# A change to a kernel

A Trainium2 kernel in raw Bass. Each change is traced through the code before it is run; then its result is given, and at the end why.

## The inputs

The reference program's inputs, by name, type and shape:

~~~text
x: float32 [2, 1024, 2048]
ctx_4096: float32 [2, 2048, 2048]
g_xattn: float32 [1]
g_ffn: float32 [1]
L0_xattn_x1_scale: float32 [1]
L0_xattn_x1_zp: float32 [1]
L0_xattn_x2_scale: float32 [1]
L0_xattn_x2_zp: float32 [1]
L0_ffn_A: float32 [4, 16, 2048]
L0_ffn_B: float32 [4, 2048, 16]
L0_ffn_Wr: float32 [4, 2048]
~~~

## The kernel

This version passes the check below. Parts that the changes do not touch are left out, as marked.

~~~python
from contextlib import ExitStack
import concourse.bass as bass
import concourse.mybir as mybir
ALU = mybir.AluOpType
ACT = mybir.ActivationFunctionType
AX = mybir.AxisListType
F32 = mybir.dt.float32
F32R = mybir.dt.float32r
BF16 = mybir.dt.bfloat16
F16 = mybir.dt.float16
I32 = mybir.dt.int32
P = 128
BANK = 512
HALF = 1024
ROUND = 1.5 * 2.0 ** 23
QMAX = 255.0
EPS = 1e-5
LORA_SCALE = 4.0
STAGES = 4
def build(nc, x, ctx_in, g_xattn, g_ffn, s1, z1, s2, z2, lora_a, lora_b, router, out):
    B, M, D = x.shape
    K, N = ctx_in.shape[1:]
    E, R, _ = lora_a.shape
    ER = E * R
    J = ER + E
    KT, NB = K // P, N // BANK
    TILES = B * M // P
    PER_B = M // P
    HALVES = 2 * KT
    Q = HALVES // PER_B
    HK = HALF // P
# ... lines 32 to 35 left out
    with ExitStack() as stack:
        def sb(name, shape, dt):
            return stack.enter_context(nc.sbuf_tensor(name, shape, dt))
        def sem(name):
            return stack.enter_context(nc.semaphore(name))
        q2 = sb("q2", [P, B, KT, N], F16)
        ctx_stage = sb("ctx_stage", [P, STAGES, HALF], F32)
        xt = sb("xt", [P, 2, D], F32)
        x1 = sb("x1", [P, 2, D], F32)
        q1T = sb("q1T", [P, 2, KT, P], F16)
        lora_bT = sb("lora_bT", [P, N], F32R)
        a_parts = sb("a_parts", [P, KT, 3, J], BF16)
# ... lines 48 to 54 left out
        ident_f = sb("ident_f", [P, P], F32)
# ... lines 56 to 69 left out
        par = small(6)
# ... lines 71 to 79 left out
        gain = small(2)
# ... lines 81 to 92 left out
        before = small(E, E)
# ... lines 94 to 106 left out
        def bank(name):
            return stack.enter_context(nc.psum_tensor(name, [P, BANK], F32))
        ps_main = [bank("ps_main0"), bank("ps_main1")]
        ps_turn = [bank("ps_turn0"), bank("ps_turn1")]
        ps_mid = bank("ps_mid")
        ps_gate = bank("ps_gate")
        ps_delta = [bank("ps_delta0"), bank("ps_delta1")]
        par_loaded, a_loaded, b_loaded = sem("par_loaded"), sem("a_loaded"), sem("b_loaded")
        x_loaded = [sem("x_loaded0"), sem("x_loaded1")]
        ctx_loaded = [sem(f"ctx_loaded{q}") for q in range(STAGES)]
        out_stored = [sem(f"out_stored{n}") for n in range(NB)]
        ident_zero, ident_ready, masks_ready = sem("ident_zero"), sem("ident_ready"), sem("masks_ready")
        par_step, consts_ready, tanh_done = sem("par_step"), sem("consts_ready"), sem("tanh_done")
        a_turned, a_split, a_step = sem("a_turned"), sem("a_split"), sem("a_step")
        b_spread, b_turned, b_split, b_step = sem("b_spread"), sem("b_turned"), sem("b_split"), sem("b_step")
        ctx_scaled, ctx_rounded = sem("ctx_scaled"), sem("ctx_rounded")
        ctx_even, ctx_odd = sem("ctx_even"), sem("ctx_odd")
        ctx2_coded = sem("ctx2_coded")
# ... lines 125 to 127 left out
        q1_turned, q1T_ready = sem("q1_turned"), sem("q1T_ready")
        main_done, x1_ready = sem("main_done"), sem("x1_ready")
# ... lines 130 to 140 left out
        def upto(b, i, per, extra):
            return per * b + extra + (i * (2 * per) if not isinstance(i, int) else 0)
        def wait(eng, s, b, i, per, extra):
            if isinstance(i, int) and per * b + extra <= 0:
                return
            eng.wait_ge(s, upto(b, i, per, extra))
        def wait_half(eng, s, b, i, n, unit=16):
            eng.wait_ge(s, unit * (b // 2 + n) + (i * unit if not isinstance(i, int) else 0))
        def slots(eng, body):
            for b in range(3):
                body(b, 0)
            with eng.Fori(0, (PER_B - 4) // 2) as i:
                body(3, i)
                body(4, i)
            body(PER_B - 1, 0)
            with eng.Fori(0, (PER_B - 2) // 2) as i:
                body(PER_B, i)
                body(PER_B + 1, i)
            body(TILES - 2, 0)
            body(TILES - 1, 0)
        def batch(b):
            return 0 if b < PER_B else 1
        def cols(n):
            return slice(n * BANK, (n + 1) * BANK)
        def half(h):
            return slice(h * HALF, (h + 1) * HALF)
        def as16(ps, dt):
            return ps[:, :].bitcast(dt)
        a_raw = x1[:, 0, :]
        b_raw = x1[:, 1, 0:HALF].rearrange("p (e c r) -> p e c r", e=E, r=R)
        b_twice = x1[:, 1, HALF:D].rearrange("p (c d e r) -> p c d e r", d=2, e=E, r=R)
        b_flat = x1[:, 1, HALF:D].rearrange("p (c j) -> p c j", j=P)
        b_cols = lora_bT[:, :].rearrange("q (p c) -> q c p", c=KT)
        NC8 = HALF // P
        @block.sync
        def _(sp):
            for n, v in enumerate((s1, s2, z1, z2, g_xattn, g_ffn)):
                sp.dma_start(par[:, n:n + 1], v.unsqueeze(0).to_broadcast([P, 1])).then_inc(par_loaded, 16)
            def load_x(b, i):
                if b >= 2:
                    wait(sp, x1_ready, b, i, NB, -NB)
                rows = bass.ts(b, P) if isinstance(i, int) else bass.ts(i * 2 + b, P)
                sp.dma_start(xt[:, b % 2, :], x_rows[rows, :]).then_inc(x_loaded[b % 2], 16)
            def load_ctx(row, h, q):
                sp.dma_start(ctx_stage[:, q, :], ctx_rows[row, half(h)]).then_inc(ctx_loaded[q], 16)
            load_x(0, 0)
            for j in range(HALVES):
                if j >= STAGES:
                    sp.wait_ge(ctx_even if j % 2 == 0 else ctx_odd, (j - STAGES) // 2 + 1)
                load_ctx(bass.ts(j // 2, P), j % 2, j % STAGES)
                if j == 3:
                    sp.dma_start(a_raw[0:ER, :], lora_a.rearrange("e r f -> (e r) f")).then_inc(a_loaded, 16)
                    sp.dma_start(a_raw[ER:J, :], router).then_inc(a_loaded, 16)
                    sp.dma_start(x1[:, 1, 0:HALF].rearrange("p (e c) -> p e c", e=E),
                                 lora_b.rearrange("e (p c) r -> p e (c r)", c=KT)).then_inc(b_loaded, 16)
            def slot(b, i):
                if b < TILES - 1:
                    load_x(b + 1, i)
                if b < PER_B:
                    for q in range(Q):
                        if b == 0:
                            sp.wait_ge(ctx_even if q % 2 == 0 else ctx_odd, (HALVES - Q) // 2 + q // 2 + 1)
                        wait(sp, ctx2_coded, b, i, Q, q + 1 - Q)
                        row = (HALVES + Q * b + q) // 2
                        rows = bass.ts(row, P) if isinstance(i, int) else bass.ts(i * Q + row, P)
                        load_ctx(rows, q % 2, q)
                if b >= 2:
                    store_out(b - 2, i, (2, 3))
                if b >= 1:
                    store_out(b - 1, i, (0, 1))
            def store_out(b, i, banks):
                rows = bass.ts(b, P) if isinstance(i, int) else bass.ts(i * 2 + b, P)
                for n in banks:
                    wait(sp, out_ready, b, i, NB, n + 1)
                    sp.dma_start(out_rows[rows, cols(n)], x1[:, b % 2, cols(n)]).then_inc(out_stored[n], 16)
            slots(sp, slot)
            store_out(TILES - 2, 0, (2, 3))
            store_out(TILES - 1, 0, range(NB))
            for n in range(NB):
                sp.wait_ge(out_stored[n], 16 * TILES)
        @block.gpsimd
        def _(pool):
            nc.gpsimd.memset(ident_h[:, :], 0.0).then_inc(ident_zero, 1)
            nc.gpsimd.memset(ident_f[:, :], 0.0).then_inc(ident_zero, 1)
            nc.gpsimd.memset(before[:, :, :], 1.0).then_inc(ident_zero, 1)
            nc.gpsimd.memset(half_neg[:, :], -0.5).then_inc(masks_ready, 1)
            pool.wait_ge(ident_zero, 3)
            for m in (ident_h, ident_f):
                nc.gpsimd.affine_select(out=m[:, :], in_=m[:, :], compare_op=ALU.not_equal, fill=1.0, base=0,
                                        pattern=[[-1, P]], channel_multiplier=1).then_inc(ident_ready, 1)
            nc.gpsimd.affine_select(out=before[:, :, :], in_=before[:, :, :], compare_op=ALU.is_gt, fill=0.0, base=0,
                                    pattern=[[1, E], [-1, E]], channel_multiplier=0).then_inc(masks_ready, 1)
            pool.wait_ge(masks_ready, 2)
            pool.wait_ge(consts_ready, 1)
            def power_x(b, i):
                wait(pool, x_var_ready, b, i, 1, 1)
                nc.gpsimd.tensor_tensor(x_rstd[:, :], x_var[:, :], half_neg[:, :], ALU.pow).then_inc(x_rstd_ready, 1)
            def power_h(b, i):
                wait(pool, h_var_ready, b, i, 1, 1)
                nc.gpsimd.tensor_tensor(h_rstd[:, :], h_var[:, :], half_neg[:, :], ALU.pow).then_inc(h_rstd_ready, 1)
            def code_x(b, i, h):
                wait(pool, x_rounded, b, i, 2, h + 1)
                wait(pool, q1_turned, b, i, 2, h)
                pool.sem_inc(pool_waited, 1)
                nc.gpsimd.tensor_scalar(q1[:, :], w1[:, :], neg_centre[:, 0:1], 1.0, ALU.add, ALU.mult).then_inc(x_coded, 1)
            def low_part(b, i, h):
                wait(pool, h2_ready, b, i, 2, h + 1)
                wait(pool, h_hi_ready, b, i, 2, h + 1)
                wait(pool, lo_turned, b, i, 2, h - 1)
                nc.gpsimd.tensor_tensor(h_lo[:, h, :], h2[:, :], h_hi[:, h, :], ALU.subtract).then_inc(h_lo_ready, 1)
            for j in range(1, HALVES, 2):
                pool.wait_ge(ctx_rounded, j + 1)
                nc.gpsimd.tensor_scalar(q2[:, 0, j // 2, half(1)], ctx_stage[:, j % STAGES, :], neg_centre[:, 1:2], 1.0,
                                        ALU.add, ALU.mult).then_inc(ctx_odd, 1)
                if j == 9:
                    power_x(0, 0)
                if j == 11:
                    code_x(0, 0, 0)
                if j == 13:
                    code_x(0, 0, 1)
            def slot(b, i):
                if b >= 1:
                    power_h(b - 1, i)
                if b < TILES - 1:
                    power_x(b + 1, i)
                if b >= 1:
                    low_part(b - 1, i, 0)
                    low_part(b - 1, i, 1)
                for h in range(2):
                    if b < TILES - 1:
                        code_x(b + 1, i, h)
            slots(pool, slot)
            power_h(TILES - 1, 0)
            for h in range(2):
                low_part(TILES - 1, 0, h)
        @block.scalar
        def _(act):
            act.wait_ge(par_loaded, 96)
            nc.scalar.activation(gates_raw[:, :], par[:, 4:6], ACT.Tanh).then_inc(tanh_done, 1)
            act.wait_ge(consts_ready, 1)
            def scale_ctx(b, i, q, n):
                wait(act, ctx_loaded[q], b, i, 16, 16 * n)
                nc.scalar.activation(ctx_stage[:, q, :], ctx_stage[:, q, :], ACT.Relu,
                                     bias=par[:, 3:4], scale=inv_s[:, 1:2]).then_inc(ctx_scaled, 1)
            def scale_x(b, i, h):
                wait(act, q_scale_ready, b, i, 1, 1)
                wait(act, x_coded, b, i, 2, h)
                nc.scalar.activation(w1[:, :], xt[:, b % 2, half(h)], ACT.Relu,
                                     bias=q_scale[:, 1:2], scale=q_scale[:, 0:1]).then_inc(x_scaled, 1)
            def copy_q1T(b, i, h):
                wait(act, q1_turned, b, i, 2, h + 1)
                nc.scalar.copy(q1T[:, b % 2, h * HK:(h + 1) * HK, :],
                               as16(ps_turn[h], F16).rearrange("p (k m) -> p k m", m=P)).then_inc(q1T_ready, 1)
            def high_part(b, i, h):
                wait(act, h_bias_ready, b, i, 1, 1)
                wait(act, hi_turned, b, i, 2, h - 1)
                nc.scalar.activation(h_hi[:, h, :], x1[:, b % 2, half(h)], ACT.Identity,
                                     bias=h_bias[:, :], scale=h_rstd[:, :]).then_inc(h_hi_ready, 1)
            def normal_half(b, i, h):
                wait(act, h_lo_ready, b, i, 2, h)
                nc.scalar.activation(h2[:, :], x1[:, b % 2, half(h)], ACT.Identity,
                                     bias=h_bias[:, :], scale=h_rstd[:, :]).then_inc(h2_ready, 1)
            def copy_hiT(b, i, h):
                wait(act, hi_turned, b, i, 2, h + 1)
                wait(act, lo_used, b, i, 2, h - 1)
                nc.scalar.copy(hT[:, h, :, :],
                               as16(ps_turn[h], F16).rearrange("p (k m) -> p k m", m=P)).then_inc(hiT_ready, 1)
            def gate_exp(b, i):
                wait(act, shifted_ready, b, i, 1, 1)
                nc.scalar.activation(expd[:, :], shifted[:, :], ACT.Exp).then_inc(exp_done, 1)
            for j in range(HALVES):
                scale_ctx(0, 0, j % STAGES, j // STAGES + 1)
                if j == 12:
                    scale_x(0, 0, 0)
                if j == 15:
                    scale_x(0, 0, 1)
                if j in (20, 21):
                    copy_q1T(0, 0, j - 20)
            def slot(b, i):
                def ctx_half(q):
                    if b < PER_B:
                        scale_ctx(b, i, q, HALVES // STAGES + 1)
                ctx_half(0)
                if b >= 1:
                    high_part(b - 1, i, 0)
                    normal_half(b - 1, i, 0)
                    high_part(b - 1, i, 1)
                ctx_half(1)
                if b >= 1:
                    normal_half(b - 1, i, 1)
                    copy_hiT(b - 1, i, 0)
                    copy_hiT(b - 1, i, 1)
                for h in range(2):
                    if b < TILES - 1:
                        scale_x(b + 1, i, h)
                    ctx_half(2 + h)
                if b < TILES - 1:
                    copy_q1T(b + 1, i, 0)
                    copy_q1T(b + 1, i, 1)
                if b >= 1:
                    gate_exp(b - 1, i)
            slots(act, slot)
            t = TILES - 1
            high_part(t, 0, 0)
            normal_half(t, 0, 0)
# ... lines 346 to 350 left out
        @block.tensor
        def _(pe):
            flag = pe.alloc_register("rest_flag_reg")
            pe.wait_ge(ident_ready, 2)
            pe.wait_ge(a_loaded, 32)
            for g in range(KT // 4):
                if g >= 2:
                    pe.wait_ge(a_split, g - 1)
                for k in range(4 * g, 4 * g + 4):
                    c = (k % 4) * J
                    mm = pe.transpose(ps_main[g % 2][:, c:c + J], a_raw[0:J, k * P:(k + 1) * P], ident_f[0:J, 0:J])
                mm.then_inc(a_turned, 1)
            pe.wait_ge(consts_ready, 1)
            pe.reg_load(flag, rest_any[0:1, 0:1])
            def turn_q1(b, i, h):
                wait(pe, x_coded, b, i, 2, h + 1)
                wait(pe, loT_ready, b, i, 2, h - 3)
                for k in range(HK):
                    mm = pe.transpose(as16(ps_turn[h], F16)[:, k * P:(k + 1) * P], q1[:, k * P:(k + 1) * P], ident_h[:, :])
                mm.then_inc(q1_turned, 1)
            def rests(b, n, acc):
                r1 = [rest_part[:, c, 0:1].to_broadcast([P, P]) for c in range(3)]
                r2 = [rest_part[:, c, 1:2].to_broadcast([P, BANK]) for c in range(3)]
                for k in range(KT):
                    for c in range(3):
                        pe.matmul(acc[:, :], r1[c], q2[:, batch(b), k, cols(n)], start=False, stop=False)
                        pe.matmul(acc[:, :], q1T[:, b % 2, k, :], r2[c], start=False, stop=False)
                        for c2 in range(3):
                            pe.matmul(acc[:, :], r1[c], r2[c2], start=False, stop=False)
            def main(b, i, n):
                acc = ps_main[n % 2]
                wait(pe, q1T_ready, b, i, 2, 2)
                wait(pe, x1_ready, b, i, NB, n - 1)
                if b == 0:
                    pe.wait_ge(a_split, KT // 4)
                for k in range(KT):
                    if b == 0 and n == 0:
                        pe.wait_ge(ctx_even, k + 1)
                        pe.wait_ge(ctx_odd, k + 1)
                    if b == PER_B and n == 0 and k == 0:
                        pe.wait_ge(ctx2_coded, HALVES)
                    if k == KT - 1:
                        with pe.If_ne(flag, 0):
                            rests(b, n, acc)
                    mm = pe.matmul(acc[:, :], q1T[:, b % 2, k, :], q2[:, batch(b), k, cols(n)],
                                   start=(k == 0), stop=(k == KT - 1))
                mm.then_inc(main_done, 1)
            def turn_h(b, i, h, src, ready, turned, free, per, extra):
                wait(pe, ready, b, i, 2, h + 1)
                wait(pe, free, b, i, per, extra)
                for k in range(HK):
                    mm = pe.transpose(as16(ps_turn[h], F16)[:, k * P:(k + 1) * P], src[:, h, k * P:(k + 1) * P], ident_h[:, :])
                mm.then_inc(turned, 1)
            def turn_hi(b, i, h):
                if b == TILES - 1:
# ... lines 406 to 408 left out
            def turn_lo(b, i, h):
                turn_h(b, i, h, h_lo, h_lo_ready, lo_turned, hiT_ready, 2, 1 + h)
            def mid_hi(b, i, h):
                wait(pe, hiT_ready, b, i, 2, h + 1)
                if h == 0:
                    wait(pe, mids_read, b, i, 1, 0)
                for k in range(HK):
                    kk = h * HK + k
                    mm = pe.matmul(ps_mid[:, 0:3 * J], hT[:, h, k, :], a_parts[:, kk, :, :].rearrange("p c j -> p (c j)"),
                                   start=(kk == 0), stop=False)
                mm.then_inc(hi_used, 1)
            def mid_lo(b, i, h):
                wait(pe, loT_ready, b, i, 2, h + 1)
                for k in range(HK):
                    kk = h * HK + k
                    mm = pe.matmul(ps_mid[:, J:3 * J], hT[:, h, k, :], a_parts[:, kk, 0:2, :].rearrange("p c j -> p (c j)"),
                                   start=False, stop=(kk == KT - 1))
                mm.then_inc(lo_used, 1)
                if h == 1:
                    mm_last = mm
                return mm
            def turn_gate(b, i):
                wait(pe, gated_ready, b, i, 1, 1)
                wait(pe, gT_ready, b, i, 1, 0)
                pe.transpose(ps_gate[:, 0:P], gated[:, :, :, :].rearrange("p d e r -> p (d e r)"),
                             ident_f[:, :]).then_inc(gate_turned, 1)
            def delta(b, i, n):
                acc = ps_delta[n % 2]
                wait(pe, gT_ready, b, i, 1, 1)
                wait(pe, out_ready, b, i, NB, n - 1)
                if b == 0:
                    pe.wait_ge(b_split, KT // 4)
                pe.matmul(acc[:, :], gT_hi[:, :], lora_bT[:, cols(n)], start=True, stop=False)
                pe.matmul(acc[:, :], gT_lo[:, :], lora_bT[:, cols(n)], start=False, stop=True).then_inc(delta_done, 1)
            turn_q1(0, 0, 0)
            turn_q1(0, 0, 1)
            for g in range(KT // 4):
                pe.wait_ge(b_spread, g // 2 + 1)
                if g >= 2:
                    pe.wait_ge(b_split, g - 1)
                for c in range(4 * g, 4 * g + 4):
                    mm = pe.transpose(ps_delta[g % 2][:, (c % 4) * P:(c % 4 + 1) * P], b_flat[:, c % NC8, :], ident_f[:, :])
                mm.then_inc(b_turned, 1)
            def slot(b, i):
                main(b, i, 0)
                if b >= 2:
                    delta(b - 2, i, 2)
                    delta(b - 2, i, 3)
                main(b, i, 1)
                if b >= 1:
                    turn_hi(b - 1, i, 0)
                    turn_hi(b - 1, i, 1)
                main(b, i, 2)
                if b >= 1:
                    mid_hi(b - 1, i, 0)
                    mid_hi(b - 1, i, 1)
                    turn_lo(b - 1, i, 0)
                    turn_lo(b - 1, i, 1)
                if b < TILES - 1:
                    turn_q1(b + 1, i, 0)
                    turn_q1(b + 1, i, 1)
                if b >= 1:
                    mid_lo(b - 1, i, 0)
                    mid_lo(b - 1, i, 1)
                main(b, i, 3)
                if b >= 1:
                    turn_gate(b - 1, i)
                    delta(b - 1, i, 0)
                    delta(b - 1, i, 1)
            slots(pe, slot)
# ... lines 479 to 492 left out
        GATE_STEPS = 9
        @block.vector
        def _(dve):
# ... lines 496 to 506 left out
            dve.wait_ge(par_step, 7)
            nc.vector.tensor_tensor(rest_tmp[:, :], rest[:, :], rest_part[:, 0, :], ALU.subtract).then_inc(par_step, 1)
            nc.vector.tensor_reduce(rest_any[:, :], rest_flag[:, :], AX.X, ALU.max).then_inc(par_step, 1)
            dve.wait_ge(par_step, 9)
            nc.vector.tensor_copy(rest_part[:, 1, :], rest_tmp[:, :]).then_inc(par_step, 1)
            dve.wait_ge(par_step, 10)
            nc.vector.tensor_tensor(rest_part[:, 2, :], rest_tmp[:, :], rest_part[:, 1, :], ALU.subtract).then_inc(par_step, 1)
            dve.wait_ge(par_step, 11)
            dve.wait_ge(tanh_done, 1)
            nc.vector.tensor_scalar(gain[:, 0:1], gates_raw[:, 0:1], par[:, 0:1], par[:, 1:2], ALU.mult, ALU.mult).then_inc(par_step, 1)
            nc.vector.tensor_scalar(gain[:, 1:2], gates_raw[:, 1:2], LORA_SCALE, None, ALU.mult).then_inc(par_step, 1)
            dve.wait_ge(par_step, 13)
            nc.vector.memset(x_stats[:, :, :], 0.0).then_inc(consts_ready, 1)
            def split_a(g):
                src = ps_main[g % 2][:, 0:4 * J].rearrange("p (k j) -> p k j", j=J)
                tmp = h2[:, 0:4 * J].rearrange("p (k j) -> p k j", j=J)
                ks = slice(4 * g, 4 * g + 4)
                dve.wait_ge(a_turned, g + 1)
                nc.vector.tensor_copy(a_parts[:, ks, 0, :], src).then_inc(a_step, 1)
                dve.wait_ge(a_step, 3 * g + 1)
                nc.vector.tensor_tensor(tmp, src, a_parts[:, ks, 0, :], ALU.subtract).then_inc(a_step, 1)
                dve.wait_ge(a_step, 3 * g + 2)
                nc.vector.tensor_copy(a_parts[:, ks, 1, :], tmp).then_inc(a_step, 1)
                dve.wait_ge(a_step, 3 * g + 3)
                nc.vector.tensor_tensor(a_parts[:, ks, 2, :], tmp, a_parts[:, ks, 1, :], ALU.subtract).then_inc(a_split, 1)
            def spread_b(r):
                if r == 0:
                    dve.wait_ge(b_loaded, 16)
                else:
                    dve.wait_ge(b_turned, 2)
                for d in range(2):
                    for e in range(E):
                        mv = nc.vector.tensor_copy(b_twice[:, :, d, e, :], b_raw[:, e, r * NC8:(r + 1) * NC8, :])
                mv.then_inc(b_spread, 1)
            def split_b(g):
                src = ps_delta[g % 2][:, :].rearrange("q (c p) -> q c p", p=P)
                tmp = h2[:, 0:BANK].rearrange("q (c p) -> q c p", p=P)
                cs = slice(4 * g, 4 * g + 4)
                dve.wait_ge(b_turned, g + 1)
                if g:
                    dve.wait_ge(b_split, g)
                nc.vector.tensor_copy(b_cols[0:ER, cs, :], src[0:ER]).then_inc(b_step, 1)
                nc.vector.tensor_copy(tmp[ER:P].bitcast(F32R), src[ER:P]).then_inc(b_step, 1)
                dve.wait_ge(b_step, 2 * g + 2)
                nc.vector.tensor_tensor(b_cols[ER:P, cs, :], src[ER:P], tmp[ER:P], ALU.subtract).then_inc(b_split, 1)
            def round_ctx(b, i, q, extra):
                wait(dve, ctx_scaled, b, i, Q, extra)
                nc.vector.tensor_scalar(ctx_stage[:, q, :], ctx_stage[:, q, :], QMAX, ROUND, ALU.min, ALU.add).then_inc(ctx_rounded, 1)
            def code_ctx(batch_of, k, q, coded):
                nc.vector.tensor_scalar(q2[:, batch_of, k, half(q % 2)], ctx_stage[:, q, :], neg_centre[:, 1:2], None,
                                        ALU.add).then_inc(coded, 1)
            def stats_x(b, i):
                wait_half(dve, x_loaded[b % 2], b, i, 1)
                for n in range(NB):
                    nc.vector.bn_stats(x_stats[:, n, :], xt[:, b % 2, cols(n)]).then_inc(x_stat_step, 1)
                wait(dve, x_stat_step, b, i, NB + 1, NB)
                dve.sem_inc(dve_waited, 1)
                nc.vector.bn_aggr(x_mv[:, :], x_stats[:, :, :].rearrange("p n s -> p (n s)")).then_inc(x_stat_step, 1)
                wait(dve, x_stat_step, b, i, NB + 1, NB + 1)
                nc.vector.tensor_scalar(x_var[:, :], x_mv[:, 1:2], EPS, None, ALU.add).then_inc(x_var_ready, 1)
            def scale_of_x(b, i):
                wait(dve, x_rstd_ready, b, i, 1, 1)
                wait(dve, x_scaled, b, i, 2, 0)
                nc.vector.tensor_scalar(q_scale[:, 0:1], x_rstd[:, :], inv_s[:, 0:1], None, ALU.mult).then_inc(q_step, 1)
                nc.vector.tensor_scalar(q_neg[:, :], x_rstd[:, :], inv_s[:, 0:1], -1.0, ALU.mult, ALU.mult).then_inc(q_step, 1)
                wait(dve, q_step, b, i, 2, 2)
                nc.vector.tensor_scalar(q_scale[:, 1:2], x_mv[:, 0:1], q_neg[:, :], par[:, 2:3], ALU.mult, ALU.add).then_inc(q_scale_ready, 1)
            def round_x(b, i, h):
                wait(dve, x_scaled, b, i, 2, h + 1)
                nc.vector.tensor_scalar(w1[:, :], w1[:, :], QMAX, ROUND, ALU.min, ALU.add).then_inc(x_rounded, 1)
            def add_main(b, i, n):
                wait(dve, main_done, b, i, NB, n + 1)
                wait(dve, out_stored[n], b, i, 16, -16)
                nc.vector.scalar_tensor_tensor(out=x1[:, b % 2, cols(n)], in0=ps_main[n % 2][:, :], scalar=gain[:, 0:1],
                                               in1=xt[:, b % 2, cols(n)], op0=ALU.mult, op1=ALU.add).then_inc(x1_ready, 1)
            def stats_h(b, i, n):
                wait(dve, x1_ready, b, i, NB, n + 1)
                nc.vector.bn_stats(h_stats[:, n, :], x1[:, b % 2, cols(n)]).then_inc(h_stat_step, 1)
            def var_h(b, i):
                wait(dve, h_stat_step, b, i, NB + 1, NB)
                dve.sem_inc(dve_waited, 1)
                nc.vector.bn_aggr(h_mv[:, :], h_stats[:, :, :].rearrange("p n s -> p (n s)")).then_inc(h_stat_step, 1)
                wait(dve, h_stat_step, b, i, NB + 1, NB + 1)
                nc.vector.tensor_scalar(h_var[:, :], h_mv[:, 1:2], EPS, None, ALU.add).then_inc(h_var_ready, 1)
            def bias_h(b, i):
                wait(dve, h_rstd_ready, b, i, 1, 1)
                nc.vector.tensor_scalar(h_bias[:, :], h_mv[:, 0:1], h_rstd[:, :], -1.0, ALU.mult, ALU.mult).then_inc(h_bias_ready, 1)
            def copy_loT(b, i, h):
                wait(dve, lo_turned, b, i, 2, h + 1)
                wait(dve, hi_used, b, i, 2, h + 1)
                nc.vector.tensor_copy(hT[:, h, :, :],
                                      as16(ps_turn[h], F16).rearrange("p (k m) -> p k m", m=P)).then_inc(loT_ready, 1)
            def gating(b, i):
                def step(n):
                    wait(dve, gate_step, b, i, GATE_STEPS, n)
# ... lines 602 to 628 left out
                nc.vector.tensor_tensor(gated[:, :, :, :],
                                        mids[:, 0:ER].rearrange("p (e r) -> p e r", r=R).unsqueeze(1).to_broadcast([P, 2, E, R]),
                                        gate[:, :].unsqueeze(1).unsqueeze(3).to_broadcast([P, 2, E, R]), ALU.mult).then_inc(gated_ready, 1)
            def split_gate(b, i):
                wait(dve, gate_turned, b, i, 1, 1)
                wait(dve, delta_done, b, i, NB, 0)
                nc.vector.tensor_copy(gT_hi[:, :], ps_gate[:, 0:P]).then_inc(gT_step, 1)
                wait(dve, gT_step, b, i, 1, 1)
                nc.vector.tensor_tensor(gT_lo[:, :], ps_gate[:, 0:P], gT_hi[:, :].bitcast(F32), ALU.subtract).then_inc(gT_ready, 1)
            def add_delta(b, i, n):
                wait(dve, delta_done, b, i, NB, n + 1)
                nc.vector.tensor_tensor(x1[:, b % 2, cols(n)], ps_delta[n % 2][:, :], x1[:, b % 2, cols(n)],
                                        ALU.add).then_inc(out_ready, 1)
            for j in range(HALVES):
                round_ctx(0, 0, j % STAGES, j + 1)
                if j % 2 == 0:
                    dve.wait_ge(ctx_rounded, j + 1)
                    code_ctx(0, j // 2, j % STAGES, ctx_even)
                if j == 5:
                    stats_x(0, 0)
                if j == 9:
                    scale_of_x(0, 0)
                if j == 12:
                    round_x(0, 0, 0)
                if j == 15:
                    round_x(0, 0, 1)
                if j in (16, 18, 20, 22):
                    split_a((j - 16) // 2)
                if j == 23:
                    spread_b(0)
                if j in (24, 25):
                    split_b(j - 24)
                if j == 26:
                    spread_b(1)
                if j in (28, 29):
                    split_b(j - 26)
            def slot(b, i):
                def ctx_half(q):
                    if b < PER_B:
                        k = (Q * b + q) // 2
                        round_ctx(b, i, q, HALVES + q + 1)
                        wait(dve, ctx_rounded, b, i, Q, HALVES + q + 1)
                        code_ctx(1, k if isinstance(i, int) else i * Q + k, q, ctx2_coded)
                if b >= 1:
                    bias_h(b - 1, i)
                ctx_half(0)
                if b < TILES - 1:
                    stats_x(b + 1, i)
                ctx_half(1)
                add_main(b, i, 0)
                if b >= 2:
                    add_delta(b - 2, i, 2)
                    add_delta(b - 2, i, 3)
                stats_h(b, i, 0)
                if b < TILES - 1:
                    scale_of_x(b + 1, i)
                add_main(b, i, 1)
                stats_h(b, i, 1)
                for h in range(2):
                    if b < TILES - 1:
                        round_x(b + 1, i, h)
                    ctx_half(2 + h)
                add_main(b, i, 2)
                stats_h(b, i, 2)
                if b >= 1:
                    copy_loT(b - 1, i, 0)
                    copy_loT(b - 1, i, 1)
                    gating(b - 1, i)
                add_main(b, i, 3)
                if b >= 1:
                    split_gate(b - 1, i)
                stats_h(b, i, 3)
                var_h(b, i)
                if b >= 1:
                    add_delta(b - 1, i, 0)
                    add_delta(b - 1, i, 1)
            slots(dve, slot)
# ... lines 706 to 715 left out
_INS = ["x", "ctx_4096", "g_xattn", "g_ffn", "L0_xattn_x1_scale", "L0_xattn_x1_zp", "L0_xattn_x2_scale",
        "L0_xattn_x2_zp", "L0_ffn_A", "L0_ffn_B", "L0_ffn_Wr"]
def kernel(**inputs):
# ... lines 719 to 723 left out
    for name in _INS:
        a = np.ascontiguousarray(inputs[name])
        arrays[f"in_{name}"] = a
        args.append(nc.dram_tensor(f"in_{name}", a.shape, mybir.dt.from_np(a.dtype), kind="ExternalInput").ap())
    shape = inputs["x"].shape
    out = nc.dram_tensor("out_x", shape, F32, kind="ExternalOutput").ap()
# ... lines 730 to 733 left out
~~~

## The check

Each version is built for the chip and then run in the instruction-level simulator with its race detector on. The run must end, and the outputs must be finite and agree with the reference within bounds. A version can fail by a data race, a semaphore race, a deadlock, NaN or inf, wrong values, a read of memory that it has not written, or a refusal by the build. The simulator fills memory that was never written with NaN and refuses most reads of bytes that still belong to an earlier tile.

## Change 1, to the kernel above

~~~diff
--- before.py
+++ after.py
@@ -111,14 +111,16 @@
         ps_mid = bank("ps_mid")
         ps_gate = bank("ps_gate")
         ps_delta = [bank("ps_delta0"), bank("ps_delta1")]
+        ps_first = ps_main + ps_delta
+        ps_small = [ps_mid, ps_gate]
         par_loaded, a_loaded, b_loaded = sem("par_loaded"), sem("a_loaded"), sem("b_loaded")
         x_loaded = [sem("x_loaded0"), sem("x_loaded1")]
         ctx_loaded = [sem(f"ctx_loaded{q}") for q in range(STAGES)]
         out_stored = [sem(f"out_stored{n}") for n in range(NB)]
         ident_zero, ident_ready, masks_ready = sem("ident_zero"), sem("ident_ready"), sem("masks_ready")
         par_step, consts_ready, tanh_done = sem("par_step"), sem("consts_ready"), sem("tanh_done")
-        a_turned, a_split, a_step = sem("a_turned"), sem("a_split"), sem("a_step")
-        b_spread, b_turned, b_split, b_step = sem("b_spread"), sem("b_turned"), sem("b_split"), sem("b_step")
+        weights_turned, weights_split = sem("weights_turned"), sem("weights_split")
+        a_step, b_spread, b_step = sem("a_step"), sem("b_spread"), sem("b_step")
         ctx_scaled, ctx_rounded = sem("ctx_scaled"), sem("ctx_rounded")
         ctx_even, ctx_odd = sem("ctx_even"), sem("ctx_odd")
         ctx2_coded = sem("ctx2_coded")
@@ -174,8 +176,6 @@
         NC8 = HALF // P
         @block.sync
         def _(sp):
-            for n, v in enumerate((s1, s2, z1, z2, g_xattn, g_ffn)):
-                sp.dma_start(par[:, n:n + 1], v.unsqueeze(0).to_broadcast([P, 1])).then_inc(par_loaded, 16)
             def load_x(b, i):
                 if b >= 2:
                     wait(sp, x1_ready, b, i, NB, -NB)
@@ -184,7 +184,9 @@
             def load_ctx(row, h, q):
                 sp.dma_start(ctx_stage[:, q, :], ctx_rows[row, half(h)]).then_inc(ctx_loaded[q], 16)
             load_x(0, 0)
-            for j in range(HALVES):
+            for n, v in enumerate((s1, s2, z1, z2, g_xattn, g_ffn)):
+                sp.dma_start(par[:, n:n + 1], v.unsqueeze(0).to_broadcast([P, 1])).then_inc(par_loaded, 16)
+            for j in range(HALVES + Q):
                 if j >= STAGES:
                     sp.wait_ge(ctx_even if j % 2 == 0 else ctx_odd, (j - STAGES) // 2 + 1)
                 load_ctx(bass.ts(j // 2, P), j % 2, j % STAGES)
@@ -193,19 +195,19 @@
                     sp.dma_start(a_raw[ER:J, :], router).then_inc(a_loaded, 16)
                     sp.dma_start(x1[:, 1, 0:HALF].rearrange("p (e c) -> p e c", e=E),
                                  lora_b.rearrange("e (p c) r -> p e (c r)", c=KT)).then_inc(b_loaded, 16)
+                if j == 7:
+                    load_x(1, 0)
             def slot(b, i):
-                if b < TILES - 1:
+                if 1 <= b < TILES - 1:
                     load_x(b + 1, i)
-                if b < PER_B:
+                if b >= 2:
+                    store_out(b - 2, i, (2, 3))
+                if b < PER_B - 1:
                     for q in range(Q):
-                        if b == 0:
-                            sp.wait_ge(ctx_even if q % 2 == 0 else ctx_odd, (HALVES - Q) // 2 + q // 2 + 1)
-                        wait(sp, ctx2_coded, b, i, Q, q + 1 - Q)
-                        row = (HALVES + Q * b + q) // 2
+                        wait(sp, ctx2_coded, b, i, Q, q + 1)
+                        row = (HALVES + Q * (b + 1) + q) // 2
                         rows = bass.ts(row, P) if isinstance(i, int) else bass.ts(i * Q + row, P)
                         load_ctx(rows, q % 2, q)
-                if b >= 2:
-                    store_out(b - 2, i, (2, 3))
                 if b >= 1:
                     store_out(b - 1, i, (0, 1))
             def store_out(b, i, banks):
@@ -248,27 +250,26 @@
                 wait(pool, h_hi_ready, b, i, 2, h + 1)
                 wait(pool, lo_turned, b, i, 2, h - 1)
                 nc.gpsimd.tensor_tensor(h_lo[:, h, :], h2[:, :], h_hi[:, h, :], ALU.subtract).then_inc(h_lo_ready, 1)
+            power_x(0, 0)
             for j in range(1, HALVES, 2):
                 pool.wait_ge(ctx_rounded, j + 1)
                 nc.gpsimd.tensor_scalar(q2[:, 0, j // 2, half(1)], ctx_stage[:, j % STAGES, :], neg_centre[:, 1:2], 1.0,
                                         ALU.add, ALU.mult).then_inc(ctx_odd, 1)
-                if j == 9:
-                    power_x(0, 0)
-                if j == 11:
-                    code_x(0, 0, 0)
+                if j in (1, 5):
+                    code_x(0, 0, j // 4)
                 if j == 13:
-                    code_x(0, 0, 1)
+                    power_x(1, 0)
+                if j in (17, 21):
+                    code_x(1, 0, (j - 17) // 4)
             def slot(b, i):
                 if b >= 1:
                     power_h(b - 1, i)
-                if b < TILES - 1:
-                    power_x(b + 1, i)
-                if b >= 1:
                     low_part(b - 1, i, 0)
                     low_part(b - 1, i, 1)
-                for h in range(2):
-                    if b < TILES - 1:
-                        code_x(b + 1, i, h)
+                if 1 <= b < TILES - 1:
+                    power_x(b + 1, i)
+                    code_x(b + 1, i, 0)
+                    code_x(b + 1, i, 1)
             slots(pool, slot)
             power_h(TILES - 1, 0)
             for h in range(2):
@@ -310,35 +311,39 @@
                 nc.scalar.activation(expd[:, :], shifted[:, :], ACT.Exp).then_inc(exp_done, 1)
             for j in range(HALVES):
                 scale_ctx(0, 0, j % STAGES, j // STAGES + 1)
-                if j == 12:
-                    scale_x(0, 0, 0)
-                if j == 15:
-                    scale_x(0, 0, 1)
-                if j in (20, 21):
-                    copy_q1T(0, 0, j - 20)
+                if j in (0, 3):
+                    scale_x(0, 0, j // 3)
+                if j in (8, 9):
+                    copy_q1T(0, 0, j - 8)
+                if j in (16, 19):
+                    scale_x(1, 0, (j - 16) // 3)
+                if j in (26, 27):
+                    copy_q1T(1, 0, j - 26)
             def slot(b, i):
                 def ctx_half(q):
                     if b < PER_B:
                         scale_ctx(b, i, q, HALVES // STAGES + 1)
-                ctx_half(0)
                 if b >= 1:
                     high_part(b - 1, i, 0)
                     normal_half(b - 1, i, 0)
                     high_part(b - 1, i, 1)
+                ctx_half(0)
                 ctx_half(1)
                 if b >= 1:
                     normal_half(b - 1, i, 1)
                     copy_hiT(b - 1, i, 0)
                     copy_hiT(b - 1, i, 1)
+                ahead = 1 <= b < TILES - 1
                 for h in range(2):
-                    if b < TILES - 1:
+                    if ahead:
                         scale_x(b + 1, i, h)
                     ctx_half(2 + h)
-                if b < TILES - 1:
+                if ahead:
                     copy_q1T(b + 1, i, 0)
+                if b >= 1:
+                    gate_exp(b - 1, i)
+                if ahead:
                     copy_q1T(b + 1, i, 1)
-                if b >= 1:
-                    gate_exp(b - 1, i)
             slots(act, slot)
             t = TILES - 1
             high_part(t, 0, 0)
@@ -351,15 +356,6 @@
         @block.tensor
         def _(pe):
             flag = pe.alloc_register("rest_flag_reg")
-            pe.wait_ge(ident_ready, 2)
-            pe.wait_ge(a_loaded, 32)
-            for g in range(KT // 4):
-                if g >= 2:
-                    pe.wait_ge(a_split, g - 1)
-                for k in range(4 * g, 4 * g + 4):
-                    c = (k % 4) * J
-                    mm = pe.transpose(ps_main[g % 2][:, c:c + J], a_raw[0:J, k * P:(k + 1) * P], ident_f[0:J, 0:J])
-                mm.then_inc(a_turned, 1)
             pe.wait_ge(consts_ready, 1)
             pe.reg_load(flag, rest_any[0:1, 0:1])
             def turn_q1(b, i, h):
@@ -379,21 +375,22 @@
                             pe.matmul(acc[:, :], r1[c], r2[c2], start=False, stop=False)
             def main(b, i, n):
                 acc = ps_main[n % 2]
-                wait(pe, q1T_ready, b, i, 2, 2)
-                wait(pe, x1_ready, b, i, NB, n - 1)
-                if b == 0:
-                    pe.wait_ge(a_split, KT // 4)
+                if b == 1 and n < 2:
+                    pe.wait_ge(x1_ready, n + 1)
+                else:
+                    wait(pe, x1_ready, b, i, NB, n - 1)
+                if b == PER_B and n == 0:
+                    pe.wait_ge(ctx2_coded, HALVES)
                 for k in range(KT):
-                    if b == 0 and n == 0:
-                        pe.wait_ge(ctx_even, k + 1)
-                        pe.wait_ge(ctx_odd, k + 1)
-                    if b == PER_B and n == 0 and k == 0:
-                        pe.wait_ge(ctx2_coded, HALVES)
+                    if n == 0 and k % HK == 0:
+                        wait(pe, q1T_ready, b, i, 2, k // HK + 1)
                     if k == KT - 1:
                         with pe.If_ne(flag, 0):
                             rests(b, n, acc)
                     mm = pe.matmul(acc[:, :], q1T[:, b % 2, k, :], q2[:, batch(b), k, cols(n)],
                                    start=(k == 0), stop=(k == KT - 1))
+                    if n == 3 and k == KT - 3:
+                        turn_gate(b - 1, i)
                 mm.then_inc(main_done, 1)
             def turn_h(b, i, h, src, ready, turned, free, per, extra):
                 wait(pe, ready, b, i, 2, h + 1)
@@ -414,6 +411,8 @@
                     wait(pe, mids_read, b, i, 1, 0)
                 for k in range(HK):
                     kk = h * HK + k
+                    if b == 0 and kk == 0:
+                        pe.wait_ge(weights_split, 8)
                     mm = pe.matmul(ps_mid[:, 0:3 * J], hT[:, h, k, :], a_parts[:, kk, :, :].rearrange("p c j -> p (c j)"),
                                    start=(kk == 0), stop=False)
                 mm.then_inc(hi_used, 1)
@@ -436,20 +435,44 @@
                 acc = ps_delta[n % 2]
                 wait(pe, gT_ready, b, i, 1, 1)
                 wait(pe, out_ready, b, i, NB, n - 1)
-                if b == 0:
-                    pe.wait_ge(b_split, KT // 4)
                 pe.matmul(acc[:, :], gT_hi[:, :], lora_bT[:, cols(n)], start=True, stop=False)
                 pe.matmul(acc[:, :], gT_lo[:, :], lora_bT[:, cols(n)], start=False, stop=True).then_inc(delta_done, 1)
             turn_q1(0, 0, 0)
             turn_q1(0, 0, 1)
-            for g in range(KT // 4):
-                pe.wait_ge(b_spread, g // 2 + 1)
-                if g >= 2:
-                    pe.wait_ge(b_split, g - 1)
-                for c in range(4 * g, 4 * g + 4):
-                    mm = pe.transpose(ps_delta[g % 2][:, (c % 4) * P:(c % 4 + 1) * P], b_flat[:, c % NC8, :], ident_f[:, :])
-                mm.then_inc(b_turned, 1)
+            def turn_weights(u):
+                dst = ps_small[u % 2]
+                if u >= 2:
+                    pe.wait_ge(weights_split, u - 1)
+                if u == 0:
+                    pe.wait_ge(a_loaded, 32)
+                for c in range(4):
+                    if u < 4:
+                        k = 4 * u + c
+                        mm = pe.transpose(dst[:, c * J:(c + 1) * J], a_raw[0:J, k * P:(k + 1) * P], ident_f[0:J, 0:J])
+                    else:
+                        pe.wait_ge(b_spread, (u - 4) // 2 + 1)
+                        mm = pe.transpose(dst[:, c * P:(c + 1) * P], b_flat[:, (4 * (u - 4) + c) % NC8, :], ident_f[:, :])
+                mm.then_inc(weights_turned, 1)
+            pe.wait_ge(q1T_ready, 2)
+            for k in range(KT):
+                pe.wait_ge(ctx_even, k + 1)
+                pe.wait_ge(ctx_odd, k + 1)
+                if k == KT - 1:
+                    with pe.If_ne(flag, 0):
+                        for n in range(NB):
+                            rests(0, n, ps_first[n])
+                for n in range(NB):
+                    mm = pe.matmul(ps_first[n][:, :], q1T[:, 0, k, :], q2[:, 0, k, cols(n)],
+                                   start=(k == 0), stop=(k == KT - 1))
+                    if k == KT - 1:
+                        mm.then_inc(main_done, 1)
+                if k < 8:
+                    turn_weights(k)
+                if k in (11, 12):
+                    turn_q1(1, 0, k - 11)
             def slot(b, i):
+                if b == 0:
+                    return
                 main(b, i, 0)
                 if b >= 2:
                     delta(b - 2, i, 2)
@@ -466,13 +489,13 @@
                     turn_lo(b - 1, i, 1)
                 if b < TILES - 1:
                     turn_q1(b + 1, i, 0)
-                    turn_q1(b + 1, i, 1)
                 if b >= 1:
                     mid_lo(b - 1, i, 0)
                     mid_lo(b - 1, i, 1)
                 main(b, i, 3)
-                if b >= 1:
-                    turn_gate(b - 1, i)
+                if b < TILES - 1:
+                    turn_q1(b + 1, i, 1)
+                if b >= 1:
                     delta(b - 1, i, 0)
                     delta(b - 1, i, 1)
             slots(pe, slot)
@@ -517,38 +540,38 @@
             nc.vector.tensor_scalar(gain[:, 1:2], gates_raw[:, 1:2], LORA_SCALE, None, ALU.mult).then_inc(par_step, 1)
             dve.wait_ge(par_step, 13)
             nc.vector.memset(x_stats[:, :, :], 0.0).then_inc(consts_ready, 1)
+            dve.wait_ge(consts_ready, 1)
             def split_a(g):
-                src = ps_main[g % 2][:, 0:4 * J].rearrange("p (k j) -> p k j", j=J)
+                src = ps_small[g % 2][:, 0:4 * J].rearrange("p (k j) -> p k j", j=J)
                 tmp = h2[:, 0:4 * J].rearrange("p (k j) -> p k j", j=J)
                 ks = slice(4 * g, 4 * g + 4)
-                dve.wait_ge(a_turned, g + 1)
+                dve.wait_ge(weights_turned, g + 1)
                 nc.vector.tensor_copy(a_parts[:, ks, 0, :], src).then_inc(a_step, 1)
                 dve.wait_ge(a_step, 3 * g + 1)
                 nc.vector.tensor_tensor(tmp, src, a_parts[:, ks, 0, :], ALU.subtract).then_inc(a_step, 1)
                 dve.wait_ge(a_step, 3 * g + 2)
                 nc.vector.tensor_copy(a_parts[:, ks, 1, :], tmp).then_inc(a_step, 1)
                 dve.wait_ge(a_step, 3 * g + 3)
-                nc.vector.tensor_tensor(a_parts[:, ks, 2, :], tmp, a_parts[:, ks, 1, :], ALU.subtract).then_inc(a_split, 1)
+                nc.vector.tensor_tensor(a_parts[:, ks, 2, :], tmp, a_parts[:, ks, 1, :], ALU.subtract).then_inc(weights_split, 1)
             def spread_b(r):
                 if r == 0:
                     dve.wait_ge(b_loaded, 16)
                 else:
-                    dve.wait_ge(b_turned, 2)
+                    dve.wait_ge(weights_turned, 6)
                 for d in range(2):
                     for e in range(E):
                         mv = nc.vector.tensor_copy(b_twice[:, :, d, e, :], b_raw[:, e, r * NC8:(r + 1) * NC8, :])
                 mv.then_inc(b_spread, 1)
             def split_b(g):
-                src = ps_delta[g % 2][:, :].rearrange("q (c p) -> q c p", p=P)
+                src = ps_small[g % 2][:, :].rearrange("q (c p) -> q c p", p=P)
                 tmp = h2[:, 0:BANK].rearrange("q (c p) -> q c p", p=P)
                 cs = slice(4 * g, 4 * g + 4)
-                dve.wait_ge(b_turned, g + 1)
-                if g:
-                    dve.wait_ge(b_split, g)
+                dve.wait_ge(weights_turned, g + 5)
+                dve.wait_ge(weights_split, g + 4)
                 nc.vector.tensor_copy(b_cols[0:ER, cs, :], src[0:ER]).then_inc(b_step, 1)
                 nc.vector.tensor_copy(tmp[ER:P].bitcast(F32R), src[ER:P]).then_inc(b_step, 1)
                 dve.wait_ge(b_step, 2 * g + 2)
-                nc.vector.tensor_tensor(b_cols[ER:P, cs, :], src[ER:P], tmp[ER:P], ALU.subtract).then_inc(b_split, 1)
+                nc.vector.tensor_tensor(b_cols[ER:P, cs, :], src[ER:P], tmp[ER:P], ALU.subtract).then_inc(weights_split, 1)
             def round_ctx(b, i, q, extra):
                 wait(dve, ctx_scaled, b, i, Q, extra)
                 nc.vector.tensor_scalar(ctx_stage[:, q, :], ctx_stage[:, q, :], QMAX, ROUND, ALU.min, ALU.add).then_inc(ctx_rounded, 1)
@@ -577,7 +600,7 @@
             def add_main(b, i, n):
                 wait(dve, main_done, b, i, NB, n + 1)
                 wait(dve, out_stored[n], b, i, 16, -16)
-                nc.vector.scalar_tensor_tensor(out=x1[:, b % 2, cols(n)], in0=ps_main[n % 2][:, :], scalar=gain[:, 0:1],
+                nc.vector.scalar_tensor_tensor(out=x1[:, b % 2, cols(n)], in0=(ps_main[n % 2] if b else ps_first[n])[:, :], scalar=gain[:, 0:1],
                                                in1=xt[:, b % 2, cols(n)], op0=ALU.mult, op1=ALU.add).then_inc(x1_ready, 1)
             def stats_h(b, i, n):
                 wait(dve, x1_ready, b, i, NB, n + 1)
@@ -639,29 +662,30 @@
                 wait(dve, delta_done, b, i, NB, n + 1)
                 nc.vector.tensor_tensor(x1[:, b % 2, cols(n)], ps_delta[n % 2][:, :], x1[:, b % 2, cols(n)],
                                         ALU.add).then_inc(out_ready, 1)
+            stats_x(0, 0)
+            scale_of_x(0, 0)
             for j in range(HALVES):
                 round_ctx(0, 0, j % STAGES, j + 1)
                 if j % 2 == 0:
                     dve.wait_ge(ctx_rounded, j + 1)
                     code_ctx(0, j // 2, j % STAGES, ctx_even)
-                if j == 5:
-                    stats_x(0, 0)
-                if j == 9:
-                    scale_of_x(0, 0)
+                if j in (1, 4):
+                    round_x(0, 0, j // 4)
+                if j in (7, 9, 11, 13):
+                    split_a((j - 7) // 2)
                 if j == 12:
-                    round_x(0, 0, 0)
-                if j == 15:
-                    round_x(0, 0, 1)
-                if j in (16, 18, 20, 22):
-                    split_a((j - 16) // 2)
-                if j == 23:
                     spread_b(0)
-                if j in (24, 25):
-                    split_b(j - 24)
-                if j == 26:
+                if j in (14, 16):
+                    split_b((j - 14) // 2)
+                if j == 10:
+                    stats_x(1, 0)
+                if j == 16:
                     spread_b(1)
-                if j in (28, 29):
-                    split_b(j - 26)
+                    scale_of_x(1, 0)
+                if j in (17, 20):
+                    round_x(1, 0, (j - 17) // 3)
+                if j in (19, 22):
+                    split_b((j - 13) // 3)
             def slot(b, i):
                 def ctx_half(q):
                     if b < PER_B:
@@ -669,36 +693,43 @@
                         round_ctx(b, i, q, HALVES + q + 1)
                         wait(dve, ctx_rounded, b, i, Q, HALVES + q + 1)
                         code_ctx(1, k if isinstance(i, int) else i * Q + k, q, ctx2_coded)
+                ahead = 1 <= b < TILES - 1
                 if b >= 1:
                     bias_h(b - 1, i)
                 ctx_half(0)
-                if b < TILES - 1:
-                    stats_x(b + 1, i)
-                ctx_half(1)
+                if b == 0:
+                    ctx_half(1)
                 add_main(b, i, 0)
+                stats_h(b, i, 0)
                 if b >= 2:
                     add_delta(b - 2, i, 2)
                     add_delta(b - 2, i, 3)
-                stats_h(b, i, 0)
-                if b < TILES - 1:
-                    scale_of_x(b + 1, i)
+                if ahead:
+                    stats_x(b + 1, i)
                 add_main(b, i, 1)
                 stats_h(b, i, 1)
-                for h in range(2):
-                    if b < TILES - 1:
-                        round_x(b + 1, i, h)
-                    ctx_half(2 + h)
+                if ahead:
+                    scale_of_x(b + 1, i)
+                if b >= 1:
+                    ctx_half(1)
+                if ahead:
+                    round_x(b + 1, i, 0)
                 add_main(b, i, 2)
                 stats_h(b, i, 2)
+                if ahead:
+                    round_x(b + 1, i, 1)
                 if b >= 1:
                     copy_loT(b - 1, i, 0)
                     copy_loT(b - 1, i, 1)
+                    ctx_half(2)
                     gating(b - 1, i)
+                    split_gate(b - 1, i)
                 add_main(b, i, 3)
-                if b >= 1:
-                    split_gate(b - 1, i)
                 stats_h(b, i, 3)
                 var_h(b, i)
+                if b == 0:
+                    ctx_half(2)
+                ctx_half(3)
                 if b >= 1:
                     add_delta(b - 1, i, 0)
                     add_delta(b - 1, i, 1)
~~~

### Trace

1. The diff, hunk by hunk.
- Names: `ps_first` = ps_main + ps_delta, `ps_small` = [ps_mid, ps_gate]. `a_turned`/`b_turned` become `weights_turned`, `a_split`/`b_split` become `weights_split`.
- Sync: x tile 0 is loaded before par; the context prologue runs to HALVES + Q; `load_x(1, 0)` at j == 7. Slot context loads run one slot ahead, and `store_out(b - 2, …)` comes before them.
- Pool: `power_x(0,0)` before the loop; `code_x(0,…)` at j = 1, 5; `power_x(1,0)` at 13; `code_x(1,…)` at 17, 21.
- Scalar: `scale_x`/`copy_q1T` for tiles 0 and 1 in the prologue; slot order changed.
- Tensor: the first block goes, with `ident_ready` and the early `a_loaded` wait. Tile 0 is a k-outer loop over four banks, with `turn_weights` at k < 8 and `turn_q1(1,…)` at k = 11, 12. `turn_gate` moves inside `main`.
- Vector: statistics for tiles 0 and 1 in the prologue; splits read `ps_small`; slot order changed.

2. Sizes. HK = 1024/128 = 8, and `h * HK + k` over two halves with `stop=(kk == KT - 1)` gives KT = 16, so HALVES = 32. `weights_split` reaching 8 agrees with 2·KT/4. NB = 4 and STAGES = 4.

3. Removed `pe.wait_ge(ident_ready, 2)`: is `ident_h` still written before PE reads it? The first PE use is in `turn_q1(0,0,0)`, behind `x_coded >= 1`. Pool reaches that increment after `pool.wait_ge(masks_ready, 2)`, and the second `masks_ready` comes from an affine_select issued after both identity ones. The Trainium skill's GPSIMD page says that a core may run ahead of the others, but that completion needs all eight. Each core finishes its identity share before the later instruction, so that completion covers them. `ident_f` is first read later still.

4. Tile 0 through the prologue. Vector runs `stats_x`, Pool `power_x`, Vector `scale_of_x`; Scalar j = 0 runs `scale_x(0,0,0)`, so x_scaled = 1. Vector j = 1 rounds, and Pool j = 1 codes (x_coded 1). PE turns half 0 (q1_turned 1). Scalar j = 3 waits x_coded 1, Vector j = 4 rounds, and Pool j = 5 waits q1_turned 1 and codes half 1. PE turns half 1 (q1_turned 2). The turn before Pool's j = 5 wait needs no context count, because `turn_q1(0, 0, 0)` stands before the k loop. Scalar j = 8, 9 copy, so q1T_ready = 2 and PE enters the k loop.

5. Weights against the k loop. Vector j = 7 waits weights_turned 1: PE at k = 0 needs ctx_even 1 and ctx_odd 1, long met. `turn_weights(2)` needs weights_split 1 (j = 7), and `turn_weights(3)` needs 2 (j = 9). `split_a(3)` at j = 13 needs turn 3, whose k = 3 needs halves 6 and 7. `turn_weights(4)` needs weights_split 3 (j = 11) and b_spread 1 (j = 12). `split_b(1)` at j = 16 needs weights_turned 6, whose k = 5 needs halves 10 and 11. `spread_b(1)` waits 6 turns before overwriting `b_twice`, after both readers. The last, `split_b(3)` at j = 22, needs turn 7 at k = 7. No cycle lies here.

6. Tile 1 in the prologue. Vector j = 10 runs `stats_x(1,0)`, behind x_loaded[1] of 16 from sync j == 7. Pool runs `power_x(1,0)` after its j = 13, and Vector j = 16 runs `scale_of_x(1,0)`. Scalar j = 16 gives x_scaled 3, and Vector j = 17 gives x_rounded 3. Pool j = 17 runs `code_x(1,0,0)`: x_rounded >= 3 and q1_turned >= 2, both met, so x_coded = 3. Scalar j = 19 gives x_scaled 4; Vector j = 20 gives x_rounded 4.

7. Pool j = 21 next. `range(1, HALVES, 2)` makes 21 the eleventh trip, so its context write brings ctx_odd to 11. Then `if j in (17, 21)` calls `code_x(1, 0, 1)`, which holds `wait(pool, q1_turned, b, i, 2, h)` = 2·1 + 1 = 3. Who raises q1_turned to 3? The two turns before the k loop make 2; the third is `turn_q1(1, 0, 0)`, from `if k in (11, 12): turn_q1(1, 0, k - 11)`.

8. Can PE reach that call? At the head of k = 11 stands `pe.wait_ge(ctx_odd, k + 1)`, that is 12. Trip k = 10 needs 11, which is met; trip 11 is not. The only increment of ctx_odd is Pool's tensor_scalar in that same loop, since Vector's `code_ctx` raises ctx_even in the prologue and ctx2_coded in the slots. The twelfth increment is Pool's j = 23, which follows the blocked `code_x(1, 0, 1)`. Pool waits for PE's third turn, and PE waits for Pool's twelfth odd half.

9. Does anything else break the cycle? x_coded is 3, so PE's own wait in `turn_q1(1,0,0)` would pass, but it stands after the k = 11 matmuls in program order. The Trainium skill's PSUM page says that matmuls start and complete in program order and that the GpSimd queue is strict FIFO, so neither side can overtake. Nor can timing help: ctx_odd stays at 11 on every schedule. Sync then stops at j = 27, which needs ctx_odd 12, and Scalar and Vector run out of loaded halves.

10. Remaining places, briefly. `add_main(0,n)` overwrites `a_raw` only after main_done, whose increment sits on k = 15 matmuls behind all the turns of `a_raw`. `mid_hi` waits weights_split 8 before it rewrites ps_mid, and the first `turn_gate` in `main(1, …, 3)` follows that wait on PE, so ps_gate is free too. In slot 1 `main` banks 0 and 1 wait x1_ready 1 and 2, which frees ps_main; the ps_delta banks are freed before `delta(0,0)` through the x1_ready 5 that `main(1,2)` demands. In slots, `store_out(b - 2, …)` before the context loads lets `add_main(b, 2)` proceed. None of these is reached before the stall.

11. Weighing. The Pool–PE cycle at ctx_odd 11 and q1_turned 2 is certain and falls in the prologue, before any output. The only early access with a loosened guard is the identity read, and `masks_ready` orders it. The forecast is a deadlock.

Verdict before the run: it deadlocks (chance of passing: 3 in 100).

### Result

The version deadlocked.

~~~text
DeadlockException: Deadlock detected!
simulate(): machine quiescent with 53 timeline(s) still parked — deadlock:
  core 0 I-114: parked on SemWait { wait: SyncWait { sync_type: semaphore, id: 127, ant_name: Some("ctx_odd"), wait_mode: sem_ge_imm, wait_value: Some(12), wait_reg: None }, receive_overhead_ns: 0 }
  core 0 I-13348: parked on SemWait { wait: SyncWait { sync_type: semaphore, id: 124, ant_name: Some("ctx_scaled"), wait_mode: sem_ge_imm, wait_value: Some(28), wait_reg: None }, receive_overhead_ns: 7 }
  core 0 I-1457: parked on SemWait { wait: SyncWait { sync_type: semaphore, id: 127, ant_name: Some("ctx_odd"), wait_mode: sem_ge_imm, wait_value: Some(12), wait_reg: None }, receive_overhead_ns: 29 }
[cut]
~~~

## Trying a fix

Steps 7 and 8 name this fault: the two `ctx_odd` waits for 12 fit PE at k = 11 and sync at j = 27, and `ctx_scaled` 28 the starved Vector. The second `code_x(1, ...)` must follow Pool's twelfth odd write, at j = 23; the printed message is cut.

~~~diff
--- before.py
+++ after.py
@@ -260,6 +260,6 @@
                 if j == 13:
                     power_x(1, 0)
-                if j in (17, 21):
-                    code_x(1, 0, (j - 17) // 4)
+                if j in (17, 23):
+                    code_x(1, 0, (j - 17) // 6)
             def slot(b, i):
                 if b >= 1:
~~~

At j = 23 Pool raises `ctx_odd` to 12 before it waits for `q1_turned` 3, so PE passes k = 11 and turns half 0. Pool then codes half 1 before j = 25 supplies the thirteenth odd half, and PE turns it at k = 12, ahead of Scalar's copy at j = 27. The remaining risk is a fault in the reordered slots or left-out lines that the prologue stall hid; the printed waits there close no cycle. Chance of passing: 86 in 100.

The patched version passed the check.

The run confirms that Pool's second `code_x(1, ...)` at j = 23 ends the deadlock and that no fault it had hidden fails this check; the patched version was not run on a chip. The patch cures the fault: Pool's second `code_x(1, ...)` stands one trip of Pool's loop later, after the increment that PE needs first. "must follow Pool's twelfth odd write" is false: keeping j = 21 and turning half 0 after PE's k = 10, which needs `ctx_odd` 11, would also break the cycle.

## Why change 1 failed

The rule comes from the code: a wait must not need an increment that another queue makes only after a wait on this queue's own later work. A chip would hang too (not run): the Trainium skill's hang-debugging page names unsatisfiable semaphore waits as a cause. In the passing kernel `turn_q1(0, 0, 0)` stood before any `ctx_odd` wait.

The trace in hindsight. The forecast was right. Steps 7 and 8 decided it, and their counts hold.

Step 9 is false where it says "Scalar and Vector run out of loaded halves". Scalar's half 26 is loaded, since sync's j = 26 needs `ctx_even` 12, which Vector's j = 22 gives. Scalar scales it, reaching `ctx_scaled` 27, then parks in `copy_q1T(1, 0, 0)`, which needs `q1_turned` 3. Vector handles that half and parks at j = 27.

No second fault was named. The patched version keeps the identity order of step 3 and the bank reuse of step 10, so the checker accepts both; the chip is not settled by that. No step guessed at left-out lines.

To carry over. When a prologue interleaves work for the next tile across queues, run each added wait by hand with the trip's semaphore counts, and check that the increment it needs is not placed behind a wait on later work, such as a later trip, of the same queue that is waiting.
